# A change to a kernel

A Trainium2 kernel in Tile for eight cores. Each change is traced through the code before it is run; then its result is given, and at the end why.

## The inputs

From the reference program:

~~~python
kernel_name = 'mk_xattn_seq_d1_seqx_r2_fa052a'
~~~

The reference program's inputs, by name, type and shape, before any split over the cores:

~~~text
x: bfloat16 [16, 512, 640]
ctx_2048: bfloat16 [16, 512, 1024]
L0_xattn_to_q_w: bfloat16 [640, 640]
L0_xattn_to_k_w: bfloat16 [1024, 640]
L0_xattn_to_v_w: bfloat16 [1024, 640]
L0_xattn_to_k_object_w: bfloat16 [1024, 640]
L0_xattn_to_v_object_w: bfloat16 [1024, 640]
L0_xattn_to_k_others_w: bfloat16 [1024, 640]
L0_xattn_to_v_others_w: bfloat16 [1024, 640]
L0_xattn_to_k_ip_w: bfloat16 [1024, 640]
L0_xattn_to_v_ip_w: bfloat16 [1024, 640]
L0_xattn_to_out_w: bfloat16 [640, 640]
L0_xattn_to_out_b: bfloat16 [640]
~~~

## The kernel

This version passes the check below.

~~~python
from contextlib import ExitStack
import concourse.bass as bass
from concourse import mybir
from concourse.libnrt import (
    PhysicalAddress,
    get_dma_mask_from_physical,
    logical_to_physical_core_id,
)
from concourse.masks import make_identity
BF = mybir.dt.bfloat16
F32 = mybir.dt.float32
AF = mybir.ActivationFunctionType
ALU = mybir.AluOpType
AX = mybir.AxisListType
PFX = "L0_xattn_to_"
SCALE = 32.0 ** -0.5
GROUPS = [list(range(8))]
SEGS = [("txt", 0, 77), ("obj", 77, 81), ("oth", 81, 85), ("ip", 85, 512)]
WK = {"txt": PFX + "k_w", "obj": PFX + "k_object_w", "oth": PFX + "k_others_w", "ip": PFX + "k_ip_w"}
WV = {"txt": PFX + "v_w", "obj": PFX + "v_object_w", "oth": PFX + "v_others_w", "ip": PFX + "v_ip_w"}
def input_shard_spec():
    allc = ("core_a", "core_b", "hbm")
    return {"x": (allc, None, None), "ctx_2048": (allc, None, None)}
def send_to_rank0(tc, cc, sem, gather, src, slot_of, store, own=lambda: None):
    for arm in tc.SwitchCoreId([mybir.EngineType.Pool, mybir.EngineType.SP], n=256):
        rank = arm.logical % 8
        first = arm.logical - rank
        node = arm.node_id_4
        me = int(arm) % 128
        zero = logical_to_physical_core_id(first, node, trn_type="TRN2")
        if rank == 0:
            own()
            total = 0
            for r in range(1, 8):
                ps = logical_to_physical_core_id(first + r, node, trn_type="TRN2")
                total += bin(get_dma_mask_from_physical(ps, zero)).count("1")
            cc.wait_inc(sem, total, acquire=[gather])
            store()
        else:
            pa = PhysicalAddress.from_phys(zero, node_id=node)
            cc.remote_dma(
                slot_of(rank), src, remote_sem=sem, pid=pa.pnc, routing_id=pa.rid,
                dma_engine_mask=get_dma_mask_from_physical(me, zero),
            )
def plain_attention(tc, ins, emit_out):
    nc = tc.nc
    x, ctx = ins["x"], ins["ctx_2048"]
    with ExitStack() as st:
        cst = st.enter_context(tc.tile_pool(name="pl_c", bufs=1))
        wp = st.enter_context(tc.tile_pool(name="pl_w", bufs=2))
        io = st.enter_context(tc.tile_pool(name="pl_io", bufs=1))
        wk = st.enter_context(tc.tile_pool(name="pl_t", bufs=2))
        ps = st.enter_context(tc.tile_pool(name="pl_ps", bufs=2, space=bass.MemoryType.PSUM))
        ident = cst.tile([128, 128], BF, name="pl_ident")
        make_identity(nc, ident[:])
        wq = cst.tile([128, 5, 640], BF, name="pl_wq")
        nc.sync.dma_start(out=wq[:], in_=ins[PFX + "q_w"].rearrange("(k p) n -> p k n", p=128))
        wo = cst.tile([128, 5, 640], BF, name="pl_wo")
        nc.sync.dma_start(out=wo[:], in_=ins[PFX + "out_w"].rearrange("(k p) n -> p k n", p=128))
        bias = cst.tile([128, 640], BF, name="pl_bias")
        nc.sync.dma_start(out=bias[:], in_=ins[PFX + "out_b"][:].unsqueeze(0).to_broadcast([128, 640]))
        for b in range(2):
            xs = io.tile([128, 4, 640], BF, name="pl_xs")
            nc.sync.dma_start(out=xs[:], in_=x[b].rearrange("(t p) c -> p t c", p=128))
            cs = io.tile([128, 4, 1024], BF, name="pl_cs")
            nc.sync.dma_start(out=cs[:], in_=ctx[b].rearrange("(t p) c -> p t c", p=128))
            xT = io.tile([128, 5, 512], BF, name="pl_xT")
            cT = io.tile([128, 8, 512], BF, name="pl_cT")
            for dst, srct, n in ((xT, xs, 5), (cT, cs, 8)):
                for k in range(n):
                    for t in range(4):
                        pt = ps.tile([128, 128], BF, name="pl_tp")
                        nc.tensor.transpose(pt[:], srct[:, t, k * 128:(k + 1) * 128], ident[:])
                        nc.vector.tensor_copy(dst[:, k, t * 128:(t + 1) * 128], pt[:])
            QT = io.tile([128, 5, 512], BF, name="pl_QT")
            KT = io.tile([128, 5, 512], BF, name="pl_KT")
            for c in range(5):
                pq = ps.tile([128, 512], F32, name="pl_mm")
                for k in range(5):
                    nc.tensor.matmul(pq[:], wq[:, k, c * 128:(c + 1) * 128], xT[:, k, :], start=(k == 0), stop=(k == 4))
                nc.scalar.copy(QT[:, c, :], pq[:])
            V = io.tile([128, 4, 640], BF, name="pl_V")
            cTm = io.tile([128, 8, 4, 128], BF, name="pl_cTm")
            nc.vector.memset(cTm[:], 0.0)
            for si, (s, lo, hi) in enumerate(SEGS):
                h1 = min(hi, 128)
                nc.vector.tensor_copy(cTm[:, :, si, lo:h1], cT[:, :, lo:h1])
            for s, lo, hi in SEGS:
                w = wp.tile([128, 8, 640], BF, name="pl_wkv")
                nc.sync.dma_start(out=w[:], in_=ins[WK[s]].rearrange("(k p) n -> p k n", p=128))
                for c in range(5):
                    pk = ps.tile([128, 512], F32, name="pl_mm")
                    for k in range(8):
                        nc.tensor.matmul(pk[:, lo:hi], w[:, k, c * 128:(c + 1) * 128], cT[:, k, lo:hi], start=(k == 0), stop=(k == 7))
                    nc.scalar.copy(KT[:, c, lo:hi], pk[:, lo:hi])
            vacc = io.tile([128, 640], F32, name="pl_vacc")
            for si, (s, lo, hi) in enumerate(SEGS):
                w = wp.tile([128, 8, 640], BF, name="pl_wkv")
                nc.sync.dma_start(out=w[:], in_=ins[WV[s]].rearrange("(k p) n -> p k n", p=128))
                for t in range(4 if s == "ip" else 1):
                    for h0 in (0, 320):
                        pv = ps.tile([128, 512], F32, name="pl_mm")
                        for k in range(8):
                            lhs = cTm[:, k, si, :] if t == 0 else cT[:, k, t * 128:(t + 1) * 128]
                            nc.tensor.matmul(pv[:, :320], lhs, w[:, k, h0:h0 + 320], start=(k == 0), stop=(k == 7))
                        if t > 0:
                            nc.vector.tensor_copy(V[:, t, h0:h0 + 320], pv[:, :320])
                        elif si == 0:
                            nc.vector.tensor_copy(vacc[:, h0:h0 + 320], pv[:, :320])
                        elif si < 3:
                            nc.vector.tensor_tensor(vacc[:, h0:h0 + 320], pv[:, :320], vacc[:, h0:h0 + 320], ALU.add)
                        else:
                            nc.vector.tensor_tensor(V[:, 0, h0:h0 + 320], pv[:, :320], vacc[:, h0:h0 + 320], ALU.add)
            for qt in range(4):
                attn = wk.tile([128, 640], BF, name="pl_attn")
                for h in range(20):
                    g, r0 = h // 4, 32 * (h % 4)
                    s_ps = ps.tile([128, 512], F32, name="pl_mm")
                    nc.tensor.matmul(s_ps[:], QT[r0:r0 + 32, g, qt * 128:(qt + 1) * 128], KT[r0:r0 + 32, g, :], start=True, stop=True)
                    m = wk.tile([128, 4], F32, name="pl_m")
                    for si, (s, lo, hi) in enumerate(SEGS):
                        nc.vector.tensor_reduce(m[:, si:si + 1], s_ps[:, lo:hi], AX.X, ALU.max)
                    nm = wk.tile([128, 4], F32, name="pl_nm")
                    nc.vector.tensor_scalar(nm[:], m[:], -SCALE, None, ALU.mult)
                    l = wk.tile([128, 4], F32, name="pl_l")
                    p = wk.tile([128, 512], BF, name="pl_p")
                    for si, (s, lo, hi) in enumerate(SEGS):
                        nc.scalar.activation(p[:, lo:hi], s_ps[:, lo:hi], AF.Exp, bias=nm[:, si:si + 1], scale=SCALE, accum_out=l[:, si:si + 1])
                    rl = wk.tile([128, 4], F32, name="pl_rl")
                    nc.vector.reciprocal(rl[:], l[:])
                    pn = wk.tile([128, 512], BF, name="pl_pn")
                    for si, (s, lo, hi) in enumerate(SEGS):
                        nc.vector.tensor_scalar(pn[:, lo:hi], p[:, lo:hi], rl[:, si:si + 1], None, ALU.mult)
                    pt = ps.tile([128, 4, 128], BF, name="pl_tp")
                    for t in range(4):
                        nc.tensor.transpose(pt[:, t, :], pn[:, t * 128:(t + 1) * 128], ident[:])
                    pT = wk.tile([128, 4, 128], BF, name="pl_pT")
                    nc.vector.tensor_copy(pT[:], pt[:])
                    po = ps.tile([128, 32], F32, name="pl_po")
                    for t in range(4):
                        nc.tensor.matmul(po[:], pT[:, t, :], V[:, t, h * 32:(h + 1) * 32], start=(t == 0), stop=(t == 3))
                    nc.scalar.copy(attn[:, h * 32:(h + 1) * 32], po[:])
                pa = ps.tile([128, 5, 128], BF, name="pl_tp")
                for k in range(5):
                    nc.tensor.transpose(pa[:, k, :], attn[:, k * 128:(k + 1) * 128], ident[:])
                aT = wk.tile([128, 5, 128], BF, name="pl_aT")
                nc.vector.tensor_copy(aT[:], pa[:])
                ob = wk.tile([128, 640], BF, name="pl_ob", bufs=3)
                xb = wk.tile([128, 640], F32, name="pl_xb")
                nc.vector.tensor_tensor(xb[:], xs[:, qt, :], bias[:], ALU.add)
                for h0 in (0, 320):
                    pj = ps.tile([128, 512], F32, name="pl_mm")
                    for k in range(5):
                        nc.tensor.matmul(pj[:, :320], aT[:, k, :], wo[:, k, h0:h0 + 320], start=(k == 0), stop=(k == 4))
                    nc.vector.tensor_tensor(ob[:, h0:h0 + 320], pj[:, :320], xb[:, h0:h0 + 320], ALU.add)
                emit_out(b, qt, ob)
Q_W, OUT_W, OUT_B = PFX + "q_w", PFX + "out_w", PFX + "out_b"
LEAD = 3.0
BIAS = 2.0
KSEG = ["txt", "obj", "oth"]
def fast_attention(tc, ins, emit_out):
    nc = tc.nc
    x, ctx = ins["x"], ins["ctx_2048"]
    st = ExitStack()
    cst = st.enter_context(tc.tile_pool(name="c", bufs=1))
    big = st.enter_context(tc.tile_pool(name="big", bufs=6))
    r_p = st.enter_context(tc.tile_pool(name="r", bufs=79))
    t_p = st.enter_context(tc.tile_pool(name="t", bufs=3))
    o_p = st.enter_context(tc.tile_pool(name="o", bufs=2))
    s_ps = st.enter_context(tc.tile_pool(name="sps", bufs=5, space=bass.MemoryType.PSUM))
    m_ps = st.enter_context(tc.tile_pool(name="mps", bufs=3, space=bass.MemoryType.PSUM))
    def row():
        return r_p.tile([128, 512], BF, name="R")
    def big_tile(shape=(128, 8, 640)):
        return big.tile(list(shape), BF, name="big")
    rl_all = cst.tile([128, 8, 20, 4], F32, name="rl_all")
    xn = [cst.tile([128, 4, 640], BF, name=f"xn{b}") for b in range(2)]
    wq = cst.tile([128, 5, 640], BF, name="wq")
    bias = cst.tile([128, 640], BF, name="bias")
    def load_x(eng, b):
        for h in range(2):
            eng.dma_start(out=xn[b][:, 2 * h:2 * h + 2], in_=x[b, 256 * h:256 * h + 256].rearrange("(t p) c -> p t c", p=128))
    def load_ctx(eng, dst, b):
        v = ctx[b].rearrange("(qb qi) (cb r) -> cb qi qb r", qi=32, cb=4)
        for cb in range(4):
            eng.dma_start(out=dst[32 * cb:32 * cb + 32], in_=v[cb])
    def load_w(eng, name):
        w = big_tile()
        v = ins[name].rearrange("(cb t ci) n -> cb ci t n", cb=4, t=8)
        for cb in range(4):
            eng.dma_start(out=w[32 * cb:32 * cb + 32], in_=v[cb])
        return w
    load_x(nc.sync, 0)
    nc.sync.dma_start(out=wq[:], in_=ins[Q_W].rearrange("(t p) n -> p t n", p=128))
    cs = [big_tile((128, 16, 256)), None]
    load_ctx(nc.sync, cs[0], 0)
    wkip = load_w(nc.sync, WK["ip"])
    wvip = load_w(nc.sync, WV["ip"])
    cs[1] = big_tile((128, 16, 256))
    load_ctx(nc.sync, cs[1], 1)
    wk = {s: load_w(nc.sync, WK[s]) for s in KSEG}
    wv = {s: load_w(nc.sync, WV[s]) for s in KSEG}
    load_x(nc.sync, 1)
    wo = big_tile((128, 5, 640))
    nc.sync.dma_start(out=wo[:], in_=ins[OUT_W].rearrange("(t p) n -> p t n", p=128))
    nc.sync.dma_start(out=bias[:], in_=ins[OUT_B][:].unsqueeze(0).to_broadcast([128, 640]))
    ident = cst.tile([128, 128], BF, name="ident")
    make_identity(nc, ident[:])
    rem = cst.tile([128, 8, 86], BF, name="rem")
    txt = cst.tile([128, 8, 154], BF, name="txt")
    sml = cst.tile([128, 8, 96], BF, name="sml")
    oo = cst.tile([128, 8, 16], BF, name="oo")
    vip = [cst.tile([128, 3, 20, 33], BF, name=f"vip{b}") for b in range(2)]
    vmix = [cst.tile([128, 4, 20, 33], BF, name=f"vmix{b}") for b in range(2)]
    srem = cst.tile([128, 20, 33], BF, name="srem")
    stxt = cst.tile([128, 20, 33], BF, name="stxt")
    ssml = cst.tile([128, 20, 33], BF, name="ssml")
    nc.gpsimd.memset(sml[:], 0.0)
    for v in vmix:
        nc.gpsimd.memset(v[:], 0.0)
    for v in vip:
        nc.gpsimd.memset(v[:, :, :, 32:33], 1.0)
    for v in (srem, stxt, ssml):
        nc.gpsimd.memset(v[:, :, 32:33], 1.0)
    cT = [[], []]
    def ctx_transpose(b):
        for t in range(8):
            c = row()
            nc.vector.transpose(c[:].rearrange("p (a c) -> p a c", c=32), cs[b][:, :, t * 32:(t + 1) * 32])
            cT[b].append(c)
            nc.gpsimd.tensor_copy(txt[:, t, b * 77:(b + 1) * 77], c[:, 0:77])
            nc.gpsimd.tensor_copy(oo[:, t, :].rearrange("p (s b n) -> p s b n", s=2, b=2)[:, :, b, :], c[:, 77:85].rearrange("p (s n) -> p s n", s=2))
            nc.gpsimd.tensor_copy(rem[:, t, b * 43:(b + 1) * 43], c[:, 469:512])
        if b == 1:
            nc.gpsimd.tensor_copy(sml[:, :, 0:26], txt[:, :, 128:154])
            nc.gpsimd.tensor_copy(sml[:, :, 32:40], oo[:, :, 0:8])
            nc.gpsimd.tensor_copy(sml[:, :, 64:72], oo[:, :, 8:16])
    xT, QT, KT = {}, {}, {}
    def evac(eng, out, in_):
        (eng.copy if eng is nc.scalar else eng.tensor_copy)(out, in_)
    def x_transpose(b, k, eng):
        ps = m_ps.tile([128, 512], BF, name="mm")
        for t in range(4):
            nc.tensor.transpose(ps[:, t * 128:(t + 1) * 128], xn[b][:, t, k * 128:(k + 1) * 128], ident[:])
        xT[b, k] = row()
        evac(eng, xT[b, k][:], ps[:])
    def q_proj(b, ct, eng):
        ps = m_ps.tile([128, 512], F32, name="mm")
        for k in range(5):
            nc.tensor.matmul(ps[:], wq[:, k, ct * 128:(ct + 1) * 128], xT[b, k][:], start=(k == 0), stop=(k == 4))
        QT[b, ct] = row()
        evac(eng, QT[b, ct][:], ps[:])
    def k_tile(b, ct):
        if (b, ct) not in KT:
            KT[b, ct] = row()
        return KT[b, ct]
    def k_ip(b, ct, eng):
        ps = m_ps.tile([128, 512], F32, name="mm")
        for k in range(8):
            nc.tensor.matmul(ps[:, :427], wkip[:, k, ct * 128:(ct + 1) * 128], cT[b][k][:, 85:512], start=(k == 0), stop=(k == 7))
        evac(eng, k_tile(b, ct)[:, :427], ps[:, :427])
    koo = cst.tile([128, 2, 5, 2, 4], BF, name="koo")
    def k_txt(ct):
        ps = m_ps.tile([128, 512], F32, name="mm")
        v = ps[:, :154].rearrange("p (b n) -> p b n", b=2)
        for k in range(8):
            nc.tensor.matmul(ps[:, :154], wk["txt"][:, k, ct * 128:(ct + 1) * 128], txt[:, k, :], start=(k == 0), stop=(k == 7))
        for b in range(2):
            nc.vector.tensor_copy(k_tile(b, ct)[:, 427:504], v[:, b, :])
    def k_oo(si):
        s = KSEG[1 + si]
        ps = m_ps.tile([128, 512], F32, name="mm")
        for ct in range(5):
            for k in range(8):
                nc.tensor.matmul(ps[:, ct * 8:ct * 8 + 8], wk[s][:, k, ct * 128:(ct + 1) * 128], oo[:, k, si * 8:si * 8 + 8], start=(k == 0), stop=(k == 7))
        nc.vector.tensor_copy(koo[:, si].rearrange("p c b n -> p (c b n)"), ps[:, :40])
        if si == 1:
            for b in range(2):
                for ct in range(5):
                    nc.gpsimd.tensor_copy(k_tile(b, ct)[:, 504:512].rearrange("p (s n) -> p s n", s=2), koo[:, :, ct, b, :])
    def v_block(lhs, w, m, dst, h0):
        ps = m_ps.tile([128, 512], F32, name="mm")
        for k in range(8):
            nc.tensor.matmul(ps[:m, :320], lhs(k), w[:, k, h0:h0 + 320], start=(k == 0), stop=(k == 7))
        nc.vector.tensor_copy(dst[:m, h0 // 32:h0 // 32 + 10, 0:32], ps[:m, :320].rearrange("p (h d) -> p h d", d=32))
    def v_small(h0):
        ps = m_ps.tile([128, 512], F32, name="mm")
        for k in range(8):
            for j, s in enumerate(KSEG):
                nc.tensor.matmul(ps[32 * j:32 * j + 32, :320], sml[:, k, 32 * j:32 * j + 32], wv[s][:, k, h0:h0 + 320], start=(k == 0), stop=(k == 7), tile_position=(0, 32 * j))
        nc.vector.tensor_copy(ssml[:96, h0 // 32:h0 // 32 + 10, 0:32], ps[:96, :320].rearrange("p (h d) -> p h d", d=32))
    def v_moves():
        for b in range(2):
            nc.sync.dma_start(out=vmix[b][0:43, 0], in_=srem[b * 43:(b + 1) * 43])
        nc.sync.dma_start(out=vmix[0][43:120, 1], in_=stxt[0:77])
        nc.sync.dma_start(out=vmix[1][43:94, 1], in_=stxt[77:128])
        nc.sync.dma_start(out=vmix[1][94:120, 1], in_=ssml[0:26])
        for b in range(2):
            nc.sync.dma_start(out=vmix[b][120:124, 2], in_=ssml[32 + 4 * b:36 + 4 * b])
            nc.sync.dma_start(out=vmix[b][124:128, 3], in_=ssml[64 + 4 * b:68 + 4 * b])
    P = {}
    def burst(b, qq, g, pair, block=None):
        nk, nq = (2, 256) if b == 0 else (4, 128)
        tiles = [s_ps.tile([128, 512], F32, name="s") for _ in range(4)]
        for i in range(nk):
            kt = nk * pair + i
            for j in range(4):
                r = slice(32 * j, 32 * j + 32)
                nc.tensor.matmul(tiles[j][:, i * nq:(i + 1) * nq], KT[b, g][r, kt * 128:(kt + 1) * 128], QT[b, g][r, qq * nq:(qq + 1) * nq], start=True, stop=True)
        for j in range(4):
            p = row()[:] if block is None else block[0][:, block[1] + j, :]
            nc.scalar.activation(p, tiles[j][:], AF.Exp, scale=SCALE)
            P[b, qq, g, pair, j] = p
    def p_slice(b, g, qt, kt, j):
        if b == 0:
            a = (kt % 2) * 256 + (qt % 2) * 128
            return P[0, qt // 2, g, kt // 2, j][:, a:a + 128]
        return P[1, qt, g, 0, j][:, kt * 128:kt * 128 + 128]
    attn = {}
    def pv_unit(b, g, qt, u, t):
        n = b * 4 + qt
        ps = m_ps.tile([128, 512], F32, name="mm")
        o = ps[:, :264].rearrange("p (h s d) -> p h s d", h=2, s=4)
        for i in range(2):
            j = 2 * u + i
            h = 4 * g + j
            nc.tensor.matmul(o[:, i], p_slice(b, g, qt, 3, j), vmix[b][:, :, h, :], start=True, stop=False)
            for kt in range(3):
                nc.tensor.matmul(o[:, i, 0, :], p_slice(b, g, qt, kt, j), vip[b][:, kt, h, :], start=False, stop=(kt == 2))
        rl = rl_all[:, n, 4 * g + 2 * u:4 * g + 2 * u + 2, :]
        nc.vector.reciprocal(rl, o[:, :, :, 32])
        nc.vector.tensor_tensor(t[:, 2 * u:2 * u + 2], o[:, :, :, 0:32], rl.unsqueeze(3).to_broadcast([128, 2, 4, 32]), ALU.mult)
    aT, xb = {}, {}
    def out_t(b, qt, ks, eng):
        pt = m_ps.tile([128, 5, 128], BF, name="mm")
        if (b, qt) not in aT:
            aT[b, qt] = o_p.tile([128, 5, 128], BF, name="aT")
            xb[b, qt] = o_p.tile([128, 640], F32, name="xb")
            nc.gpsimd.tensor_tensor(xb[b, qt][:], xn[b][:, qt, :], bias[:], ALU.add)
        for i, k in enumerate(ks):
            nc.tensor.transpose(pt[:, i, :], attn[b, qt][:, k * 128:(k + 1) * 128], ident[:])
        evac(eng, aT[b, qt][:, ks[0]:ks[-1] + 1, :], pt[:, :len(ks), :])
    ob, ops = {}, {}
    def out_m(b, qt, ks, pool=None):
        for h0 in (0, 320):
            if ks[0] == 0:
                ops[b, qt, h0] = (pool or m_ps).tile([128, 512], F32, name="s" if pool else "mm")
            ps = ops[b, qt, h0]
            for k in ks:
                nc.tensor.matmul(ps[:, :320], aT[b, qt][:, k, :], wo[:, k, h0:h0 + 320], start=(k == 0), stop=(k == 4))
            if ks[-1] == 4:
                if h0 == 0:
                    ob[b, qt] = o_p.tile([128, 640], BF, name="ob", bufs=3)
                nc.vector.tensor_tensor(ob[b, qt][:, h0:h0 + 320], ps[:, :320], xb[b, qt][:, h0:h0 + 320], ALU.add)
    A0 = [(0, 0, g, 0) for g in range(5)]
    A1 = [(0, 1, g, 0) for g in range(5)]
    later = [(0, qh, g, 1) for qh in range(2) for g in range(5)]
    later += [(1, qt, g, 0) for qt in range(4) for g in range(5)]
    def vb(b, t, h0):
        v_block(lambda k: cT[b][k][:, 85 + t * 128:213 + t * 128], wvip, 128, vip[b][:, t], h0)
    halves = (0, 320)
    with tc.manual_schedule(engines={mybir.EngineType.PE, mybir.EngineType.DVE, mybir.EngineType.Pool}):
        ctx_transpose(0)
        for k in range(5):
            x_transpose(0, k, nc.scalar)
        for ct in range(5):
            q_proj(0, ct, nc.scalar)
        for ct in range(5):
            k_ip(0, ct, nc.scalar if ct == 0 else nc.vector)
            if ct > 0:
                burst(*A0[ct - 1])
        ctx_transpose(1)
        vl = [(0, t, h0) for t in range(3) for h0 in halves]
        vb(*vl[0])
        burst(*A0[4])
        for i in range(5):
            vb(*vl[i + 1])
            burst(*A1[i])
        for ct in range(5):
            k_txt(ct)
        for ct in range(2):
            k_ip(1, ct, nc.vector)
        k_oo(0)
        for ct in range(2, 4):
            k_ip(1, ct, nc.vector)
        k_oo(1)
        k_ip(1, 4, nc.vector)
        burst(*later[0])
        for h0 in halves:
            v_block(lambda k: rem[:, k, :], wvip, 86, srem, h0)
        burst(*later[1])
        for h0 in halves:
            v_block(lambda k: txt[:, k, 0:128], wv["txt"], 128, stxt, h0)
        burst(*later[2])
        for h0 in halves:
            v_small(h0)
        v_moves()
        burst(*later[3])
        vb(1, 0, 0)
        later = later[4:]
        v1 = [(t, h0) for t in range(3) for h0 in halves][1:]
        ready = {}
        clk = {"PE": 0.0, "ACT": 0.0, "DVE": 0.0, "Pool": 0.0}
        banks = [0.0] * 3
        sbanks = [0.0] * 5
        live = 15 + 8 + 56
        work = []
        class Task:
            def __init__(self, key, pe, deps, evac, fn, *a, eng="DVE", rows=0, due=99, bank=True, pool=0.0, pre=0.0):
                self.key, self.pe, self.deps, self.evac, self.fn, self.a = key, pe, deps, evac, fn, a
                self.eng, self.rows, self.due, self.bank, self.pool, self.pre = eng, rows, due, bank, pool, pre
            def start(self):
                t = clk["PE"]
                for d in self.deps:
                    if d not in ready:
                        return None
                    t = max(t, ready[d])
                if self.bank:
                    t = max(t, min(banks))
                return t
            def run(self):
                t = self.start()
                adds = None
                if self.pool:
                    d = max(clk["DVE"], t + self.pe + 0.2) + self.evac
                    adds = nc.vector if max(clk["Pool"], d) + 1.05 > d + 0.35 + BIAS else nc.gpsimd
                self.fn(*self.a, *([adds] if self.pool else []))
                clk["PE"] = t + self.pe
                end = clk["PE"] + 0.2
                if self.pre:
                    clk["Pool"] = max(clk["Pool"], t) + self.pre
                if self.evac:
                    clk[self.eng] = max(clk[self.eng], end) + self.evac
                    end = clk[self.eng] + 0.08
                if self.bank:
                    banks.remove(min(banks))
                    banks.append(end)
                if self.pool and adds is nc.vector:
                    clk["DVE"] += 0.35
                    end = clk["DVE"] + 0.1
                elif self.pool:
                    clk["Pool"] = max(clk["Pool"], end) + self.pool
                    end = clk["Pool"] + 0.1
                ready[self.key] = end
        first = {(1, g): later.index((1, 0, g, 0)) for g in range(5)}
        def proj(i):
            if i < 5:
                t, h0 = v1[i]
                return Task(("v1", i), 1.32, [], .42, vb, 1, t, h0, rows=-8 if i == 4 else 0)
            if i < 10:
                k = i - 5
                return Task(("xT", k), .3, [], .5, x_transpose, 1, k, nc.scalar, eng="ACT", rows=1, due=first[1, 0] - 3)
            ct = i - 10
            return Task(("Q", ct), 1.33, [("xT", k) for k in range(5)], .5, q_proj, 1, ct, nc.vector, rows=-4 if ct == 4 else 1, due=first[1, ct] - 2)
        tt = {}
        def pv_a(b, g, qt):
            if (b, qt) not in attn:
                attn[b, qt] = o_p.tile([128, 640], BF, name="attn", bufs=4)
            tt[b, g, qt] = t_p.tile([128, 4, 4, 32], BF, name="t")
            pv_unit(b, g, qt, 0, tt[b, g, qt])
        def pv_b(b, g, qt, eng):
            t = tt[b, g, qt]
            pv_unit(b, g, qt, 1, t)
            t2 = t_p.tile([128, 4, 2, 32], BF, name="t2")
            eng.tensor_tensor(t2[:], t[:, :, 0:2, :], t[:, :, 2:4, :], ALU.add)
            eng.tensor_tensor(attn[b, qt][:, g * 128:(g + 1) * 128].rearrange("p (h d) -> p h d", d=32), t2[:, :, 0, :], t2[:, :, 1, :], ALU.add)
        npj = 0
        order = [(0, g, 2 * qh + i) for qh in range(2) for g in range(5) for i in range(2)]
        order += [(1, g, qt) for qt in range(4) for g in range(5)]
        for b, g, qt in order:
            end = (b, g, qt) == (1, 4, 3)
            p_dep = [("P", b, qt // 2 if b == 0 else qt, g)] + [("v1", i) for i in range(5 * b)]
            if end:
                work.append(Task(("T", b, qt, 0), .25, [("attn", b, qt, gg) for gg in range(4)], .45, out_t, b, qt, range(4), nc.scalar, eng="ACT", pre=1.35))
                work.append(Task(("M", b, qt, 0), 1.3, [("T", b, qt, 0)], 0, out_m, b, qt, range(4), s_ps, bank=False))
            work.append(Task(("pva", b, g, qt), .29, p_dep, .54, pv_a, b, g, qt))
            work.append(Task(("attn", b, qt, g), .29, p_dep + [("pva", b, g, qt)], .54, pv_b, b, g, qt, pool=1.05))
            if npj < 15:
                work.append(proj(npj))
                npj += 1
            if end:
                work.append(Task(("T", b, qt), .1, [("attn", b, qt, g)], .2, out_t, b, qt, [4], nc.vector))
                work.append(Task(("M", b, qt), .35, [("T", b, qt), ("M", b, qt, 0)], .8, out_m, b, qt, [4], s_ps, bank=False))
            elif g == 4:
                work.append(Task(("T", b, qt), .35, [("attn", b, qt, gg) for gg in range(5)], .58, out_t, b, qt, range(5), nc.scalar, eng="ACT", pre=1.35))
                work.append(Task(("M", b, qt), 1.65, [("T", b, qt)], .8, out_m, b, qt, range(5)))
        for g in range(4):
            ready["P", 0, 0, g] = 0.0
        total, done = sum(w.pe for w in work) - 5, 0.0
        n = 0
        sends = []
        blocks = []
        where = {}
        n_blocks = 3
        def release(w):
            nonlocal live
            nonlocal pvs
            if w.key[0] != "attn":
                return
            pvs += 1
            _, b, qt, g = w.key
            keys = [(1, qt, g, 0)] if b == 1 else [(0, qt // 2, g, p) for p in range(2)]
            for k in keys:
                pv_left[k] = pv_left.get(k, 1 if b == 1 else 2) - 1
                if pv_left[k] == 0:
                    if where.get(k) is None:
                        live -= 4
                    else:
                        where[k][2] -= 1
                        if where[k][1:] == [2, 0]:
                            blocks.remove(where[k])
        pv_left = {}
        pvs = 0
        def room():
            if live + 4 <= 79:
                return True
            return len(blocks) < n_blocks or any(x[1] < 2 for x in blocks)
        def place(k):
            nonlocal live
            if live + 4 <= 79:
                live += 4
                return None
            x = next((x for x in blocks if x[1] < 2), None)
            if x is None:
                x = [big_tile((128, 10, 512)), 0, 0]
                blocks.append(x)
            x[1] += 1
            x[2] += 1
            where[k] = x
            return (x[0], 4 * (x[1] - 1))
        def run_task(w):
            nonlocal live, done
            work.remove(w)
            w.run()
            live += w.rows
            done += w.pe
            release(w)
            if w.key[0] == "M" and len(w.key) == 3:
                sends.append((ready[w.key], w.key[1], w.key[2]))
        while work or n < len(later):
            while sends and sends[0][0] <= max(clk["PE"], clk["Pool"]) + 0.2:
                _, b, qt = sends.pop(0)
                emit_out(b, qt, ob[b, qt])
                clk["Pool"] += 0.3
            while True:
                due = next((w for w in work if w.due <= n), None) if n < len(later) else None
                if due is None:
                    break
                run_task(due)
            t = clk["PE"]
            best, when = None, 1e9
            if n < len(later) and room() and n <= LEAD + len(later) * pvs / 40:
                best, when = "burst", max(t, sorted(sbanks)[3], ready.get(("Q", later[n][2]), 0) if later[n][0] else 0)
                if when <= t + 0.15:
                    when = -1
            if when > 0:
                for w in work[:20]:
                    s = w.start()
                    if s is not None and s < when - 0.1:
                        best, when = w, s
                        if s <= t + 0.05:
                            break
            if best == "burst":
                b, qq, g, pair = later[n]
                burst(*later[n], place(later[n]))
                t = max(t, when) + 0.6
                clk["PE"] = t
                sb = sorted(sbanks)
                for i in range(4):
                    clk["ACT"] = max(clk["ACT"], t + 0.1) + 0.48
                    sb[i] = clk["ACT"] + 0.1
                sbanks = sb
                live -= 2 * ((b == 0 and qq == 1 and pair == 1) or (b == 1 and qq == 3))
                if pair == 1 or b == 1:
                    ready["P", b, qq, g] = clk["ACT"] + 0.15
                n += 1
            else:
                assert best is not None
                run_task(best)
        for _, b, qt in sends:
            emit_out(b, qt, ob[b, qt])
    return rl_all, st
def kernel(tc, ins, outs):
    nc = tc.nc
    out = outs[0].rearrange("b s c -> (b s) c")
    gather = nc.dram_tensor("gather", [8, 8, 128, 640], BF)
    with tc.collective(replica_groups=GROUPS, shared_outs=[gather[:]], sems=8) as cc:
        cc.wait_entry_barrier(synchronizes=[gather[:]])
        def emit_out(b, qt, ob):
            n = b * 4 + qt
            def store():
                nc.sync.dma_start(out=out.rearrange("(r n p) c -> r n p c", r=8, n=8)[1:8, n], in_=gather[1:8, n])
            send_to_rank0(tc, cc, cc.sems[n], gather[:, n], ob[:], lambda r: gather[r, n], store,
                          lambda: nc.sync.dma_start(out=out[n * 128:(n + 1) * 128, :], in_=ob[:]))
        rl_all, st = fast_attention(tc, ins, emit_out)
        st.close()
~~~

## The check

Each version is built for the chip and then run in the instruction-level simulator with its race detector on. The run must end, and the outputs must be finite and agree with the reference within bounds. A version can fail by a data race, a semaphore race, a deadlock, NaN or inf, wrong values, a read of memory that it has not written, or a refusal by the build. The simulator fills memory that was never written with NaN and refuses most reads of bytes that still belong to an earlier tile. Tile gives a tile its slot at its first write; tiles of one tag take their slots in the order in which the code first writes them, while other ready work may be reordered; a deadlock over slots is found when the kernel is built.

## Change 1, to the kernel above

~~~diff
--- before.py
+++ after.py
@@ -317,19 +317,29 @@
             return P[0, qt // 2, g, kt // 2, j][:, a:a + 128]
         return P[1, qt, g, 0, j][:, kt * 128:kt * 128 + 128]
     attn = {}
-    def pv_unit(b, g, qt, u, t):
+    def pv(b, g, qt, eng):
+        if (b, qt) not in attn:
+            attn[b, qt] = o_p.tile([128, 640], BF, name="attn", bufs=4)
+        t = t_p.tile([128, 4, 4, 32], BF, name="t")
         n = b * 4 + qt
-        ps = m_ps.tile([128, 512], F32, name="mm")
-        o = ps[:, :264].rearrange("p (h s d) -> p h s d", h=2, s=4)
-        for i in range(2):
-            j = 2 * u + i
-            h = 4 * g + j
-            nc.tensor.matmul(o[:, i], p_slice(b, g, qt, 3, j), vmix[b][:, :, h, :], start=True, stop=False)
-            for kt in range(3):
-                nc.tensor.matmul(o[:, i, 0, :], p_slice(b, g, qt, kt, j), vip[b][:, kt, h, :], start=False, stop=(kt == 2))
-        rl = rl_all[:, n, 4 * g + 2 * u:4 * g + 2 * u + 2, :]
-        nc.vector.reciprocal(rl, o[:, :, :, 32])
-        nc.vector.tensor_tensor(t[:, 2 * u:2 * u + 2], o[:, :, :, 0:32], rl.unsqueeze(3).to_broadcast([128, 2, 4, 32]), ALU.mult)
+        parts = []
+        for u in range(2):
+            ps = m_ps.tile([128, 512], F32, name="mm")
+            o = ps[:, :264].rearrange("p (h s d) -> p h s d", h=2, s=4)
+            for i in range(2):
+                j = 2 * u + i
+                h = 4 * g + j
+                nc.tensor.matmul(o[:, i], p_slice(b, g, qt, 3, j), vmix[b][:, :, h, :], start=True, stop=False)
+                for kt in range(3):
+                    nc.tensor.matmul(o[:, i, 0, :], p_slice(b, g, qt, kt, j), vip[b][:, kt, h, :], start=False, stop=(kt == 2))
+            rl = rl_all[:, n, 4 * g + 2 * u:4 * g + 2 * u + 2, :]
+            nc.vector.reciprocal(rl, o[:, :, :, 32])
+            parts.append((o, rl))
+        for u, (o, rl) in enumerate(parts):
+            nc.vector.tensor_tensor(t[:, 2 * u:2 * u + 2], o[:, :, :, 0:32], rl.unsqueeze(3).to_broadcast([128, 2, 4, 32]), ALU.mult)
+        t2 = t_p.tile([128, 4, 2, 32], BF, name="t2")
+        eng.tensor_tensor(t2[:], t[:, :, 0:2, :], t[:, :, 2:4, :], ALU.add)
+        eng.tensor_tensor(attn[b, qt][:, g * 128:(g + 1) * 128].rearrange("p (h d) -> p h d", d=32), t2[:, :, 0, :], t2[:, :, 1, :], ALU.add)
     aT, xb = {}, {}
     def out_t(b, qt, ks, eng):
         pt = m_ps.tile([128, 5, 128], BF, name="mm")
@@ -406,7 +416,7 @@
         live = 15 + 8 + 56
         work = []
         class Task:
-            def __init__(self, key, pe, deps, evac, fn, *a, eng="DVE", rows=0, due=99, bank=True, pool=0.0, pre=0.0):
+            def __init__(self, key, pe, deps, evac, fn, *a, eng="DVE", rows=0, due=99, bank=1, pool=0.0, pre=0.0):
                 self.key, self.pe, self.deps, self.evac, self.fn, self.a = key, pe, deps, evac, fn, a
                 self.eng, self.rows, self.due, self.bank, self.pool, self.pre = eng, rows, due, bank, pool, pre
             def start(self):
@@ -416,7 +426,7 @@
                         return None
                     t = max(t, ready[d])
                 if self.bank:
-                    t = max(t, min(banks))
+                    t = max(t, sorted(banks)[self.bank - 1])
                 return t
             def run(self):
                 t = self.start()
@@ -432,9 +442,9 @@
                 if self.evac:
                     clk[self.eng] = max(clk[self.eng], end) + self.evac
                     end = clk[self.eng] + 0.08
-                if self.bank:
+                for _ in range(self.bank):
                     banks.remove(min(banks))
-                    banks.append(end)
+                banks.extend([end - 0.35 * (self.bank - 1), end][2 - self.bank:])
                 if self.pool and adds is nc.vector:
                     clk["DVE"] += 0.35
                     end = clk["DVE"] + 0.1
@@ -444,26 +454,15 @@
                 ready[self.key] = end
         first = {(1, g): later.index((1, 0, g, 0)) for g in range(5)}
         def proj(i):
-            if i < 5:
+            if i >= 10:
+                i -= 10
                 t, h0 = v1[i]
                 return Task(("v1", i), 1.32, [], .42, vb, 1, t, h0, rows=-8 if i == 4 else 0)
-            if i < 10:
-                k = i - 5
-                return Task(("xT", k), .3, [], .5, x_transpose, 1, k, nc.scalar, eng="ACT", rows=1, due=first[1, 0] - 3)
-            ct = i - 10
+            if i < 5:
+                k = i
+                return Task(("xT", k), .3, [], .6, x_transpose, 1, k, nc.vector, rows=1, due=first[1, 0] - 3)
+            ct = i - 5
             return Task(("Q", ct), 1.33, [("xT", k) for k in range(5)], .5, q_proj, 1, ct, nc.vector, rows=-4 if ct == 4 else 1, due=first[1, ct] - 2)
-        tt = {}
-        def pv_a(b, g, qt):
-            if (b, qt) not in attn:
-                attn[b, qt] = o_p.tile([128, 640], BF, name="attn", bufs=4)
-            tt[b, g, qt] = t_p.tile([128, 4, 4, 32], BF, name="t")
-            pv_unit(b, g, qt, 0, tt[b, g, qt])
-        def pv_b(b, g, qt, eng):
-            t = tt[b, g, qt]
-            pv_unit(b, g, qt, 1, t)
-            t2 = t_p.tile([128, 4, 2, 32], BF, name="t2")
-            eng.tensor_tensor(t2[:], t[:, :, 0:2, :], t[:, :, 2:4, :], ALU.add)
-            eng.tensor_tensor(attn[b, qt][:, g * 128:(g + 1) * 128].rearrange("p (h d) -> p h d", d=32), t2[:, :, 0, :], t2[:, :, 1, :], ALU.add)
         npj = 0
         order = [(0, g, 2 * qh + i) for qh in range(2) for g in range(5) for i in range(2)]
         order += [(1, g, qt) for qt in range(4) for g in range(5)]
@@ -472,20 +471,19 @@
             p_dep = [("P", b, qt // 2 if b == 0 else qt, g)] + [("v1", i) for i in range(5 * b)]
             if end:
                 work.append(Task(("T", b, qt, 0), .25, [("attn", b, qt, gg) for gg in range(4)], .45, out_t, b, qt, range(4), nc.scalar, eng="ACT", pre=1.35))
-                work.append(Task(("M", b, qt, 0), 1.3, [("T", b, qt, 0)], 0, out_m, b, qt, range(4), s_ps, bank=False))
-            work.append(Task(("pva", b, g, qt), .29, p_dep, .54, pv_a, b, g, qt))
-            work.append(Task(("attn", b, qt, g), .29, p_dep + [("pva", b, g, qt)], .54, pv_b, b, g, qt, pool=1.05))
+                work.append(Task(("M", b, qt, 0), 1.3, [("T", b, qt, 0)], 0, out_m, b, qt, range(4), s_ps, bank=0))
+            work.append(Task(("attn", b, qt, g), .58, p_dep, .93, pv, b, g, qt, pool=1.05, bank=2))
             if npj < 15:
                 work.append(proj(npj))
                 npj += 1
             if end:
                 work.append(Task(("T", b, qt), .1, [("attn", b, qt, g)], .2, out_t, b, qt, [4], nc.vector))
-                work.append(Task(("M", b, qt), .35, [("T", b, qt), ("M", b, qt, 0)], .8, out_m, b, qt, [4], s_ps, bank=False))
+                work.append(Task(("M", b, qt), .35, [("T", b, qt), ("M", b, qt, 0)], .8, out_m, b, qt, [4], s_ps, bank=0))
             elif g == 4:
                 work.append(Task(("T", b, qt), .35, [("attn", b, qt, gg) for gg in range(5)], .58, out_t, b, qt, range(5), nc.scalar, eng="ACT", pre=1.35))
                 work.append(Task(("M", b, qt), 1.65, [("T", b, qt)], .8, out_m, b, qt, range(5)))
         for g in range(4):
-            ready["P", 0, 0, g] = 0.0
+            ready["P", 0, 0, g] = 1.8
         total, done = sum(w.pe for w in work) - 5, 0.0
         n = 0
         sends = []
~~~

### Trace

1. The hunks, in order.
 - `pv_unit` becomes `pv`: two `mm` PSUM tiles per call, both reciprocals, then both multiplies, then the adds on `eng`; tags `t`, `t2`, `attn`.
 - `bank` becomes a count (0, 1 or 2) in `Task`; `start` uses `sorted(banks)[self.bank - 1]`; `run` removes and appends that many entries.
 - `proj` is reordered: indices 0-4 give `x_transpose` on DVE, 5-9 give `q_proj`, 10-14 give `vb`. It touches R rows and `mm` banks.
 - `pv_a` and `pv_b` go; one `attn` task of `bank=2` replaces two.
 - `ready["P", 0, 0, g]` goes from 0.0 to 1.8.

2. Is the merged `pv` sound inside three `mm` slots? The PE fills ps0, then ps1. DVE does reciprocal 0, reciprocal 1, multiply 0, multiply 1. Two slots are held at once and a third is free. Every reader of ps0 and ps1 precedes the next `pv` in code order, so in-order queues can release them. Each unit still has its own bank, and `t`'s first write, `t2`'s first write and the `attn` writes come in the same order per call. The 264 fp32 columns fit 2 KiB. Nothing fails there.

3. Is the bank bookkeeping consistent? For `bank=1` the list `[end, end][1:]` has one entry. For `bank=2`, `[end - 0.35, end][0:]` has two. For `bank=0`, `[...][2:]` is empty and the removal loop does not run. `banks` stays at length 3, so no index goes out of range.

4. Operands: `x_transpose(1, k, nc.vector)` goes through `evac` to `tensor_copy`, reading a BF PSUM tile and writing an SBUF row. VectorE may read PSUM at any dtype, so the operand is legal. `q_proj` depends on all five `("xT", k)`, still named alike. `vb` keys `("v1", i)` are i = 0..4 after `i -= 10`, as `p_dep` expects.

5. Rows of tag R, `bufs=79`. Which are live when the task loop starts? KT has 5 for each batch, 10 rows. QT for batch 0 has 5. `cT[1]` has 8, still read by the remaining `vb(1, t, h0)` in `v1`. The bursts A0 (5), A1 (5) and `later[0..3]` (4) were issued with `block=None`, four rows each, 56 rows. The sum is 15 + 8 + 56 = 79, exactly the pool, matching `live = 15 + 8 + 56`. `cT[0]` and the batch 0 `xT` rows had their last readers earlier and are free.

6. Could one of those 79 be dead already? KT[0,g] and QT[0,g] are read again by the remaining bursts `(0, 1, g, 1)`. KT[1,g] is read by all batch 1 bursts. The A0, A1 and `later` rows are read only by `pv`, none of which has been issued. So the pool is full, with no spare.

7. First pass of the loop by hand. `clk["PE"] = 0`, n = 0. `room()`: 83 > 79, but `len(blocks) < 3`, so True. `n <= 3`. `when` = 0, set to -1, so a burst goes first: `(0, 0, 4, 1)`, placed in a `big` block, taking no R row. PE becomes 0.6. The ACT clock steps give sbanks 1.28, 1.76, 2.24, 2.72 and 0. n = 1. This burst is not the last reader of KT[0,4] or QT[0,4], since `(0, 1, 4, 1)` comes later, so no R row is freed.

8. Second pass. No `due` applies: xT has `due = first[1, 0] - 3` = 6 - 3 = 3, and n = 1. The burst `when` is `sorted(sbanks)[3]` = 2.24. The first work entry, `("attn", 0, 0, 0)`, starts at max(0.6, 1.8, 0) = 1.8. The second entry is now `("xT", 0)`: no deps, start 0.6, which is below 1.7 and at most t + 0.05. It is chosen and runs before any `pv`.

9. What does it need? `xT[b, k] = row()` is an 80th R tile, first written by the DVE `tensor_copy`. `Task.start` checks PSUM banks but never rows; only bursts consult `room()`. `live` becomes 80.

10. Does the order free a row soon enough? Continue: PE 0.9, DVE 1.7, banks 0, 0, 1.78. `xT1` runs at 0.9 (DVE 2.3, banks 0, 1.78, 2.38). `attn` still starts at 1.8, so `xT2` runs at 1.2 (DVE 2.9, banks 1.78, 2.38, 2.98). At t = 1.5 `attn` needs `banks` index 1, 2.38, not below 2.14; `xT3` starts at 1.78 and runs. So at least four xT tasks are emitted before the first `pv`, and `live` reaches 83.

11. Follow the engines. `tc.manual_schedule` names PE, DVE and Pool, so both queues keep the code's order. DVE's `xT0` copy waits for an R slot. The earliest releases are A0 g=0 and its pair 1 rows, after `pv` (0,0,0) and (0,0,1); `cT[1]` after the last `vb`; or KT/QT after later bursts. All are PE work behind `xT3`. On PE, `xT0`, `xT1` and `xT2` take the three `mm` slots; `xT3`'s transposes need a fourth tile, free only once the `xT0` copy has read the first. That copy waits for the row. The cycle closes: copy, row, later PE matmul, `xT3` transpose, bank, copy.

12. Could ACT work break it? The A0, A1 and `later` exps only write rows; the one new exp set goes to a block. No ACT access is the last reader of an R row. Before the change, the first five projections were `vb`, which take no row, and the `pv` tasks were ready at 0.0. That likely kept the row count inside 79.

13. Remaining places: `big` holds `wvip`, `wo` and up to three blocks, 5 of 6 slots, even with `wvip` held longer. `emit_out`, the semaphores and the DRAM side are untouched.

14. Weighing: the merged `pv` and bank count hold. The row shortage is fixed by the emitted order, not timing, and precedes any value. The forecast is a slot deadlock over tag R, found while building.

Verdict before the run: it deadlocks (chance of passing: 4 in 100).

### Result

The version deadlocked.

~~~text
concourse.bass_interp.DeadlockException: Deadlock detected!
Tile R_1099 (needed by I-1100, InstTensorCopy from kernel.py::240) is waiting for a slot of tag 'R' (without tag= or offset=, a tile's tag is its name) of pool 'r' (bufs=79); all of that tag's slots are held by R_1059, R_1061, R_1063, R_1065, R_290, R_298, R_306, R_314, R_322, R_333, R_344, R_358, R_360, R_362, R_364, R_375, R_389, R_391, R_393, R_395, R_406, R_420, R_422, R_424, R_426, R_437, R_451, R_453, R_455, R_457, R_459, R_464, R_469, R_474, R_479, R_484, R_489, R_494, R_524, R_526, R_528, R_530, R_554, R_556, R_558, R_560, R_584, R_586, R_588, R_590, R_614, R_616, R_618, R_620, R_644,  [cut]
Tile mm_1115 (needed by I-1116, InstMatmult from kernel.py::244) is waiting for a slot of tag 'mm' (without tag= or offset=, a tile's tag is its name) of pool 'mps' (bufs=3); all of that tag's slots are held by mm_1094, mm_1101, mm_1108.
If the tiles on a line above must be live at the same time, raise bufs= for their tag or give some of them another tag.
Core 0, ins I-1107, InstTensorCopy from kernel.py::240 deadlocked waiting for instruction I-1100, InstTensorCopy from kernel.py::240 to start in instruction I-1107
Core 0, ins I-1114, InstTensorCopy from kernel.py::240 deadlocked waiting for instruction I-1107, InstTensorCopy from kernel.py::240 to start in instruction I-1114
Core 0, ins I-1117, InstMatmult from kernel.py::244 deadlocked waiting for instruction I-1116, InstMatmult from kernel.py::244 to start in instruction I-1117
Core 0, ins I-1118, InstMatmult from kernel.py::244 deadlocked waiting for instruction I-1117, InstMatmult from kernel.py::244 to start in instruction I-1118
Core 0, ins I-1121, InstTensorCopy from kernel.py::240 deadlocked waiting for instruction I-1118, InstMatmult from kernel.py::244 to complete in instruction I-1121
Core 0, ins I-1121, InstTensorCopy from kernel.py::240 deadlocked waiting for instruction I-1117, InstMatmult 
~~~

## Trying a fix

Steps 9 to 11 found this. R_1099 is the first batch 1 xT row, wanted by copy I-1100 while all 79 R slots are held. mm_1115 belongs to the fourth transpose task, and mm_1094, mm_1101 and mm_1108 to the three before it. The list of R holders is cut.

~~~diff
--- before.py
+++ after.py
@@ -421,4 +421,6 @@
                 self.eng, self.rows, self.due, self.bank, self.pool, self.pre = eng, rows, due, bank, pool, pre
             def start(self):
+                if self.key[0] in ("xT", "Q") and live >= 79:
+                    return None
                 t = clk["PE"]
                 for d in self.deps:
@@ -542,5 +544,5 @@
                 clk["Pool"] += 0.3
             while True:
-                due = next((w for w in work if w.due <= n), None) if n < len(later) else None
+                due = next((w for w in work if w.due <= n and w.start() is not None), None) if n < len(later) else None
                 if due is None:
                     break
@@ -548,5 +550,5 @@
             t = clk["PE"]
             best, when = None, 1e9
-            if n < len(later) and room() and n <= LEAD + len(later) * pvs / 40:
+            if n < len(later) and room() and n <= LEAD + len(later) * pvs / 40 and (later[n][0] == 0 or ("Q", later[n][2]) in ready):
                 best, when = "burst", max(t, sorted(sbanks)[3], ready.get(("Q", later[n][2]), 0) if later[n][0] else 0)
                 if when <= t + 0.15:
~~~

Every xT and Q task now waits until `live` is below 79. The first two `attn` tasks need no row and free eight. Q4, whose net count is -4, is gated too, so it cannot overtake Q3. A delayed due task is skipped, and a batch 1 burst waits for its Q. The new risk is the assertion on `best`, but the ready `attn` tasks of groups 0 to 3 prevent an early stall. Other tags keep few live tiles, so a pass is likely. Chance of passing: 88 in 100.

The patched version passed the check.

The run confirms that the deadlock is gone and that the assertion on `best` did not fire. It does not show which of the three hunks were needed, and the patched version was not run on a chip. The patch cures the fault and keeps the merged `pv`, the bank counts, the new projection order and the 1.8. It gives up emitting an xT or Q task early while every row is live.

## Why change 1 failed

Tag `R` has `bufs=79`, all of them held, and the PE and DVE queues keep the emitted order. A row's first write waits for a slot, and the uses that free one may stand later in the code only if they do not themselves wait behind that write. Here they did: they stood on PE behind the fourth transpose task, which waited for an `mm` slot that the first xT copy had to free. `Task.start` looked at banks and not at `live`. The kernel before the change had the same unguarded choice, but put the rowless `vb` projections first and made `pv` ready at 0.0.

On a chip. The build stops while the instructions are being ordered, so no program exists and nothing reaches a chip.

The trace in hindsight. The forecast before the first run was right. Steps 8 to 11 decided it and hold. The message settles that three xT tiles hold the `mm` slots, that the fourth transpose task waits, and that DVE stops at the first xT copy. Step 12's remark that the old order "kept the row count inside 79" was reasoned from the task order, with the old loop not traced to its end, and does not hold: at n = 3 the old loop emits all five xT tasks with `live` at 75, which makes 80. The pass of the patched version agrees with the row count, though its loop was not traced to the end either.

To carry over. When a hand scheduler's task order or ready times change, replay its first picks and recount the slots of every pool tag each task takes, since a check on banks does not cover rows.
